# A change to a kernel

A Trainium2 kernel in Tile for eight cores. Each change is traced through the code before it is run; then its result is given, and at the end why.

## The inputs

From the reference program:

~~~python
kernel_name = 'mk_vit_tower_cls_d1_tok_img1024_r4_2f946e'
~~~

The reference program's inputs, by name, type and shape, before any split over the cores:

~~~text
x: bfloat16 [64, 3, 96, 96]
cls_tok: bfloat16 [1, 1, 256]
L0_tok_W: bfloat16 [768, 256]
L0_tok_b: bfloat16 [256]
L0_attn_norm1_w: bfloat16 [256]
L0_attn_norm1_b: bfloat16 [256]
L0_attn_wq: bfloat16 [256, 256]
L0_attn_bq: bfloat16 [256]
L0_attn_wk: bfloat16 [256, 256]
L0_attn_bk: bfloat16 [256]
L0_attn_wv: bfloat16 [256, 256]
L0_attn_bv: bfloat16 [256]
L0_attn_wg: bfloat16 [256, 256]
L0_attn_bg: bfloat16 [256]
L0_attn_wo: bfloat16 [256, 256]
L0_attn_bo: bfloat16 [256]
L0_attn_gn_w: bfloat16 [256]
L0_attn_gn_b: bfloat16 [256]
L0_attn_norm2_w: bfloat16 [256]
L0_attn_norm2_b: bfloat16 [256]
L0_attn_w_in: bfloat16 [256, 1364]
L0_attn_b_in: bfloat16 [1364]
L0_attn_w_out: bfloat16 [682, 256]
L0_attn_b_out: bfloat16 [256]
L0_ffn_gate_w: bfloat16 [64, 256]
L0_ffn_gate_bias: bfloat16 [64]
L0_ffn_eg_w: bfloat16 [64, 128, 256]
L0_ffn_eu_w: bfloat16 [64, 128, 256]
L0_ffn_ed_w: bfloat16 [64, 256, 128]
L0_ffn_sg_w: bfloat16 [256, 256]
L0_ffn_su_w: bfloat16 [256, 256]
L0_ffn_sd_w: bfloat16 [256, 256]
~~~

## The kernel

This version passes the check below. Parts that the changes do not touch are left out, as marked.

~~~python
import numpy as np
from concourse import bass, mybir
BF, F16, F32 = mybir.dt.bfloat16, mybir.dt.float16, mybir.dt.float32
ACT = mybir.ActivationFunctionType
ALU = mybir.AluOpType
AX = mybir.AxisListType
EPS = 1e-5
TILES = [(0, 111), (112, 111), (224, 74)]
FCH = [(j * 128, min(128, 682 - j * 128)) for j in range(6)]
T = 298
def input_shard_spec():
    ax = ("core_a", "core_b", "hbm")
    return {"x": (ax, None, None, None), "L0_ffn_eg_w": (ax, None, None), "L0_ffn_eu_w": (ax, None, None),
            "L0_ffn_ed_w": (ax, None, None)}
def _consts():
# ... lines 16 to 24 left out
        for ch in range(2):
# ... lines 26 to 31 left out
    par = np.zeros((128, 2), np.float32)
# ... lines 33 to 47 left out
    blob = np.concatenate([raw(ident, bf), raw(ident, np.float16), raw(lists, bf), raw(indp, bf), raw(fl, np.float32)], 1)
    return dict(blob=blob.view(bf), D=D.reshape(128, -1).astype(np.float16))
def kernel(tc, ins, outs):
    nc = tc.nc
    out = outs[0]
    C = {k: nc.inline_tensor(v, name="cst_" + k) for k, v in _consts().items()}
# ... lines 54 to 57 left out
    with ExitStack() as es:
        cp = es.enter_context(tc.tile_pool(name="const", bufs=1))
        sp = es.enter_context(tc.tile_pool(name="work", bufs=1))
        dp = es.enter_context(tc.tile_pool(name="dram", bufs=1, space=bass.MemoryType.DRAM))
        def load(eng, shape, src, name, dt=BF):
            t = cp.tile(shape, dt, name=name)
            eng.dma_start(out=t[:], in_=src)
            return t
        epst = cp.tile([128, 2], F32, name="epst")
        nc.vector.memset(epst[:, 0:1], EPS)
        nc.vector.memset(epst[:, 1:2], EPS * EPS)
        zero = cp.tile([128, 256], BF, name="zero")
        nc.vector.memset(zero[:], 0.0)
# ... lines 71 to 88 stand in the diff
        row = 0
        for k in ["norm1_w", "norm1_b", "bq", "bk", "bg"]:
            nc.gpsimd.dma_start(out=vecs[row:row + 2, 0, :], in_=w[k].rearrange("(a p) -> a p", p=128))
            VI[k] = row
            row += 2
        row = 0
        for k in ["gn_w", "gn_b", "norm2_w", "norm2_b"]:
            nc.gpsimd.dma_start(out=vecs[row:row + 2, 1, :], in_=w[k].rearrange("(a p) -> a p", p=128))
            VI[k] = 32 + row
            row += 2
        for k, off in (("bu", 0), ("bgg", 682)):
            nc.gpsimd.dma_start(out=vecs[row:row + 5, 1, :], in_=w["b_in"][off:off + 640].rearrange("(a p) -> a p", p=128))
            nc.gpsimd.dma_start(out=vecs[row + 5:row + 6, 1, 0:42], in_=w["b_in"][off + 640:off + 682][None, :])
            VI[k] = 32 + row
            row += 6
        rows = cp.tile([1, 3, 256], BF, name="rows")
        W = {}
        for k in ["wq", "wk", "wg", "wv"]:
            W[k] = load(nc.sync, [128, 2, 256], w[k].rearrange("(k p) e -> p k e", p=128), k)
        nc.sync.dma_start(out=rows[:, 0, :], in_=w["bv"][None, :])
        wen = cp.tile([128, 8, 3, 256], BF, name="wen", tag="big")
        for a, b in ((0, 2), (2, 8)):
            nc.sync.dma_start(out=wen[:, a:b, 0, :], in_=w["eg_w"][a:b].rearrange("l i h -> i l h"))
            nc.sync.dma_start(out=wen[:, a:b, 1, :], in_=w["eu_w"][a:b].rearrange("l i h -> i l h"))
            nc.sync.dma_start(out=wen[:, a:b, 2, :], in_=w["ed_w"][a:b].rearrange("l (p k) i -> p l (k i)", k=2))
        Dm = load(nc.sync, [128, 4, 444], C["D"][:, :].rearrange("p (r f) -> p r f", r=4), "Dm", F16)
        W["wo"] = load(nc.sync, [128, 2, 256], w["wo"].rearrange("(k p) e -> p k e", p=128), "wo")
        nc.sync.dma_start(out=rows[:, 1, :], in_=w["bo"][None, :])
        w_in = load(nc.sync, [128, 2, 1364], w["w_in"].rearrange("(k p) e -> p k e", p=128), "w_in")
        w_out = cp.tile([128, 6, 256], BF, name="w_out")
        nc.sync.dma_start(out=w_out[:, 0:5, :], in_=w["w_out"][0:640, :].rearrange("(k p) e -> p k e", p=128))
        nc.sync.dma_start(out=w_out[0:42, 5, :], in_=w["w_out"][640:682, :])
        nc.sync.dma_start(out=rows[:, 2, :], in_=w["b_out"][None, :])
        gw = load(nc.sync, [64, 256], w["gate_w"][:, :], "gw")
        gbias = cp.tile([128, 64], BF, name="gbias")
        nc.sync.dma_start(out=gbias[:], in_=w["gate_bias"][None, :].broadcast_to([128, 64]))
        wsn = cp.tile([128, 2, 3, 256], BF, name="wsn")
        nc.sync.dma_start(out=wsn[:, :, 0, :], in_=w["sg_w"].rearrange("(c p) h -> p c h", p=128))
        nc.sync.dma_start(out=wsn[:, :, 1, :], in_=w["su_w"].rearrange("(c p) h -> p c h", p=128))
        for c in range(2):
            nc.sync.dma_start(out=wsn[:, c, 2, :].rearrange("p (k i) -> p k i", k=2),
                              in_=w["sd_w"][:, c * 128:c * 128 + 128].rearrange("(p k) i -> p k i", k=2))
        pinned = cp.tile([1, 1], F32, name="pinned")
        onesr = cp.tile([1, 128], BF, name="onesr")
# ... lines 133 to 139 stand in the diff
                tc.tile_pool(name="wk", bufs=2) as wk:
            def padded(name, width=T):
                t = sp.tile([128, 2, width], F16, name=name)
                nc.gpsimd.memset(t[:, :, 111:112], 0.0)
                nc.gpsimd.memset(t[:, :, 223:224], 0.0)
# ... lines 145 to 152 stand in the diff
            comb = sp.tile([128, 3, 64], F16, name="comb")
            nc.gpsimd.memset(comb[:], 0.0)
            onec = cp.tile([128, 1], F16, name="onec")
            nc.gpsimd.memset(onec[:], 1.0)
            lst = sp.tile([1, 72], I32, name="lst")
            nc.gpsimd.memset(lst[:], 0)
            wsT = sp.tile([128, 2, 6, 128], BF, name="wsT")
            weT = sp.tile([128, 8, 6, 128], BF, name="weT")
            wall = dp.tile([8, 8, 128, 768], BF, name="wall")
            mvs = [sp.tile([128, 3, 2], F32, name=f"mv{i}") for i in range(2)]
            for t in mvs:
                nc.vector.memset(t[:], 1.0)
            vec = [None, None]
            def rsqrt(dst, src, tmp):
                nc.vector.tensor_scalar(dst.bitcast(I32), src.bitcast(I32), -0.5, float(0x5F3759DF), op0=ALU.mult, op1=ALU.add)
                for _ in range(2):
                    nc.vector.scalar_tensor_tensor(tmp, dst, -0.5, dst, op0=ALU.mult, op1=ALU.mult)
                    nc.vector.tensor_tensor(tmp, tmp, src, op=ALU.mult)
                    nc.vector.scalar_tensor_tensor(dst, tmp, 1.5, dst, op0=ALU.add, op1=ALU.mult)
            def prep(src, dst, tag, e1, e2):
                wp = (psS if tag[0] == "S" else ps).tile([128, 6, 128], BF, tag=tag, name="wp")
                sv = src.rearrange("p a f -> p (a f)")
                for b in range(6):
                    nc.tensor.transpose(wp[:, b, :], sv[:, b * 128:b * 128 + 128], identb[:])
                e1(dst[:, 0:4], wp[:, 0:4])
                e2(dst[:, 4:6].rearrange("p a f -> p (a f)").rearrange("p (h k) -> p k h", k=2), wp[:, 4:6])
            ac, vc = nc.scalar.copy, nc.vector.tensor_copy
            es2 = es.enter_context(ExitStack())
            cc = es2.enter_context(tc.collective(replica_groups=[list(range(8))], shared_outs=[wall[:]], sems=1))
            (recv,) = cc.sems
# ... lines 183 to 196 stand in the diff
                vec[a] = cp.tile([128, 32], F32, name=f"vec{a}")
# ... lines 198 to 205 stand in the diff
            h = [sp.tile([128, 256], F32, name=f"h{i}") for i in range(3)]
            x0 = [sp.tile([128, 256], F32, name=f"x0{i}") for i in range(3)]
            def patch(c):
                vc(xr[:, c], xs[:, c].rearrange("p py (gw px) -> p gw py px", px=16))
                pp = ps.tile([128, 6, 96], BF, tag="A", name="pA")
                for g in range(6):
                    nc.tensor.transpose(pp[:, g, :], xr[:, c, g].rearrange("p py px -> p (py px)"), identb[0:96, 0:96])
# ... lines 213 to 313 stand in the diff
            def scores(i):
                t0, n = TILES[i]
                for r in range(4):
                    s = psS.tile([128, 4, 111], F32, tag=f"S{r}", name="sps")
                    for ch in range(2):
                        for j in range(2):
                            nc.tensor.matmul(s[:n, ch * 2 + j, :n], kT[j][r * 32:r * 32 + 32, ch, t0:t0 + n],
                                             qT[r * 32:r * 32 + 32, ch, t0:t0 + n], start=True, stop=True)
                    sps[i, r] = s
            def mask(i, r):
                n = TILES[i][1]
                q3 = lambda a: a.rearrange("p (a q) -> p a q", a=4)[:, :, :n]
                src = sps[i, r][:n, :, :n]
                if r % 2:
                    raw = wk.tile([128, 444], F16, tag="raw")
                    ac(q3(raw[:n]), src)
                    src = q3(raw[:n])
                nc.vector.tensor_tensor(q3(sTp[i % 2][:n, r, 0:444]), src, q3(Dm[:n, r, :]), op=ALU.mult)
            def av(i):
                n = TILES[i][1]
                rp = rps[i] = ps.tile([128, 256], F32, tag="B", name="pB")
                for hd in range(16):
                    ch, r, j = hd // 8, (hd % 8) // 2, hd % 2
                    c0 = (ch * 2 + j) * 111
                    nc.tensor.matmul(rp[:, hd * 16:hd * 16 + 16], sTp[i % 2][:n, r, c0:c0 + 128], vs[i][:n, hd * 16:hd * 16 + 16],
                                     start=True, stop=True)
                sq = sqs[i] = wk.tile([128, 256], F32, tag="sq", name="sq")
                nc.scalar.activation(sq[:n], rp[:n], ACT.Square, scale=0.25)
            def red(i):
                n = TILES[i][1]
                var = vars_[i] = wk.tile([128, 16], F32, tag="var", name="var")
                nc.vector.tensor_reduce(var[:n], sqs[i][:n].rearrange("p (h d) -> p h d", d=16), AX.X, ALU.add)
                nc.scalar.activation(var[:n], var[:n], ACT.Sqrt, bias=epst[:n, 0:1])
            def gnm(i):
                n = TILES[i][1]
                var = vars_[i]
                nc.vector.reciprocal(var[:n], var[:n])
                gn = gns[i] = wk.tile([128, 256], F16, tag="z", name="gn")
                nc.vector.tensor_tensor(gn[:n].rearrange("p (h d) -> p h d", d=16), rps[i][:n].rearrange("p (h d) -> p h d", d=16),
                                        var[:n].unsqueeze(2).broadcast_to([n, 16, 16]), op=ALU.mult)
                tps[i] = tr2(gn, n)
# ... lines 355 to 361 stand in the diff
                    nc.tensor.matmul(ap_[:n], gateb[:, ch, t0:t0 + n], W["wo"][:, ch, :], start=False, stop=False)
                for ch in range(2):
                    nc.tensor.matmul(ap_[:n], mT[:, ch, :n], W["wo"][:, ch, :], start=False, stop=ch == 1)
            def ln2a(i):
                n = TILES[i][1]
                x1 = x1s[i] = wk.tile([128, 256], F32, tag="x1", name="x1")
                nc.vector.tensor_tensor(x1[:n], aps[i][:n], x0[i][:n], op=ALU.add)
                rr[i] = sp.tile([128, 256], F32, name=f"r1{i}")
                nc.gpsimd.tensor_tensor(rr[i][:n], x1[:n], h[i][:n], op=ALU.add)
                hi[i] = sp.tile([128, 256], F16, name=f"hi{i}")
                lo[i] = sp.tile([128, 256], F16, name=f"lo{i}")
                nc.gpsimd.tensor_copy(hi[i][:n], rr[i][:n])
                nc.gpsimd.tensor_tensor(lo[i][:n], rr[i][:n], hi[i][:n], op=ALU.subtract)
                st = wk.tile([128, 6], F32, tag="st")
                mv = wk.tile([128, 2], F32, tag="mv")
                rs = wk.tile([128, 1], F32, tag="rs")
                nc.vector.bn_stats(st[:n], x1[:n])
                nc.vector.bn_aggr(mv[:n], st[:n])
                nc.scalar.activation(rs[:n], mv[:n, 1:2], ACT.Sqrt, bias=epst[:n, 0:1])
                if i == 2:
                    pin(ACT.Silu, rs[0:1, 0:1])
                return mv, rs
# ... lines 384 to 398 stand in the diff
            mask(1, 1)
            red(0)
            mask(1, 2)
            gnm(0)
# ... lines 403 to 408 stand in the diff
            red(1)
            mask(2, 1)
# ... lines 411 to 442 stand in the diff
                gp = ps.tile([128, T], F32, tag="B", name="pB")
                for k in range(2):
                    nc.tensor.matmul(up[:fn], w_in[:, k, f0:f0 + fn], x2T[:, k, :], start=k == 0, stop=k == 1)
                for k in range(2):
                    nc.tensor.matmul(gp[:fn], w_in[:, k, 682 + f0:682 + f0 + fn], x2T[:, k, :], start=k == 0, stop=k == 1)
                s = wk.tile([128, T], F16, tag="s")
                nc.scalar.activation(s[:fn], up[:fn], ACT.Silu, bias=V("bu", j)[:fn])
                f = wk.tile([128, T], F16, tag="f")
                nc.vector.scalar_tensor_tensor(f[:fn], gp[:fn], V("bgg", j)[:fn], s[:fn], op0=ALU.add, op1=ALU.mult)
                if j > 0:
                    ffn_down(j - 1, fl)
                if j == 1:
                    gps = psS.tile([128, 2, 64], BF, tag="S3", name="gps")
# ... lines 456 to 495 stand in the diff
                for k in range(2):
                    nc.tensor.matmul(gp[:], wg(k), xT[:, k, 0:T], start=k == 0, stop=k == 1)
                for k in range(2):
                    nc.tensor.matmul(up[:], wg(2 + k), xT[:, k, 0:T], start=k == 0, stop=k == 1)
                s = wk.tile([128, T], F16, tag="s", name="s")
                nc.scalar.activation(s[:], gp[:], ACT.Silu)
                return s, up
            def down(m, wd, last=False):
                for i, (t0, n) in enumerate(TILES):
                    nc.tensor.matmul(yp[i][:n], m[:, t0:t0 + n], wd, start=False, stop=last, skip_group_check=True)
            sc = sp.tile([128, 3, 64], F32, name="sc")
            nc.scalar.activation(sc[:], lp[:], ACT.Tanh, scale=0.5)
            sh = gu(lambda b: wsT[:, 0, b, :])
            nc.vector.scalar_tensor_tensor(sc[:], sc[:], 0.5, gb32[:].unsqueeze(1).broadcast_to([128, 3, 64]), op0=ALU.mult, op1=ALU.add)
            gs = sp.tile([128, 3, 8], F32, name="gs")
            s4 = sc[:].rearrange("p t (g e) -> p (t g) e", e=8)
            nc.vector.tensor_reduce(gs[:].rearrange("p t g -> p (t g)"), s4, AX.X, ALU.max)
            m8 = sp.tile([128, 3, 8], F32, name="m8")
            for i in range(3):
                nc.vector.max(m8[:, i], gs[:, i])
            nc.vector.tensor_tensor(gs[:], gs[:], m8[:, :, 3:4].broadcast_to([128, 3, 8]), op=ALU.is_ge)
            nc.vector.tensor_tensor(s4, s4, gs[:].rearrange("p t g -> p (t g)").unsqueeze(2).broadcast_to([128, 24, 8]), op=ALU.mult)
            t8 = sp.tile([128, 3, 8], F32, name="t8")
# ... lines 519 to 552 stand in the diff
            vc(lst[:, 4:68], lp_[:])
            vc(lst[:, 0:1], t4[0:1, 1:2])
# ... lines 555 to 561 stand in the diff
                if c:
                    s, up = gu(lambda b: wsT[:, 1, b, :])
                m = wk.tile([128, T], F16, tag="ms", name="ms")
                nc.vector.tensor_tensor(m[:], up[:], s[:], op=ALU.mult)
                ms.append(m)
            for c in range(2):
# ... lines 568 to 575 stand in the diff
            SP = [ENG.SP]
            total = nc.values_load(lst[0:1, 0:1], min_val=1, max_val=64, skip_runtime_bounds_check_because=why)
            def chunk(c, ids):
                if c % 2 == 0:
                    _, ids = nc.values_load_multi_w_load_instructions(lst[0:1, 4 + 2 * c:8 + 2 * c], engines=SP, min_val=0, max_val=63,
# ... lines 581 to 591 stand in the diff
                return ids
            def nest(c, ids):
                ids = chunk(c, ids)
                def end():
                    for k in (2 * c, 2 * c + 1):
                        down(mm[k % 4], wsl[k % NS][:, 512:768], last=k % 2 == 1)
                if c == 31:
# ... lines 599 to 606 left out
            for i, (t0, n) in enumerate(TILES):
                (ac if i == 1 else vc)(fin[i][:n], yp[i][:n])
            es2.close()
        every = [cp.tile([128, 8, 256], BF, name=f"every{i}") for i in range(3)]
        ov = out.rearrange("(r i) n d -> (i n) r d", r=8)
        with tc.collective(replica_groups=[list(range(8))], shared_outs=[e[:] for e in every], sems=3) as c2:
            for i, (t0, n) in enumerate(TILES):
                c2.remote_dma_broadcast_einops(every[i][:n], fin[i][:n], remote_sem=c2.sems[i], repeat="R p f -> S p R f")
            for i, (t0, n) in enumerate(TILES):
                c2.wait_inc(c2.sems[i], 16, acquire=[every[i][:n]])
        for i, (t0, n) in enumerate(TILES):
            (nc.sync, nc.scalar, nc.sync)[i].dma_start(out=ov[i * 111:i * 111 + n], in_=every[i][:n])
~~~

## The check

Each version is built for the chip and then run in the instruction-level simulator with its race detector on. The run must end, and the outputs must be finite and agree with the reference within bounds. A version can fail by a data race, a semaphore race, a deadlock, NaN or inf, wrong values, a read of memory that it has not written, or a refusal by the build. The simulator fills memory that was never written with NaN and refuses most reads of bytes that still belong to an earlier tile. Tile gives a tile its slot at its first write; tiles of one tag take their slots in the order in which the code first writes them, while other ready work may be reordered; a deadlock over slots is found when the kernel is built.

## Change 1, to the kernel above

~~~diff
--- before.py
+++ after.py
@@ -71,18 +71,19 @@
         xs = cp.tile([96, 3, 8, 96], BF, name="xs", tag="xs")
         xv = w["x"].rearrange("b c (g py) w -> c b g (py w)", py=8)
         blob = cp.tile([128, 634], BF, name="blob")
-        nc.scalar.dma_start(out=blob[:, 0:634], in_=C["blob"][:, :])
         tokw = cp.tile([128, 6, 256], BF, name="tokw")
         tv = w["tok_W"].rearrange("(k p) e -> p k e", p=128)
         for c in range(3):
             nc.sync.dma_start(out=xs[:, c].rearrange("p py w -> p (py w)"), in_=xv[c])
+            if c == 0:
+                nc.sync.dma_start(out=blob[:, 0:634], in_=C["blob"][:, :])
         nc.sync.dma_start(out=tokw[:], in_=tv)
         identb, identh = blob[:, 0:128], blob[:, 128:256].bitcast(F16)
         lists, ind = blob[0:64, 256:386], blob[0:2, 386:498]
         iot, par = blob[0:64, 498:628].bitcast(F32), blob[:, 628:632].bitcast(F32)
         clsb = cp.tile([2, 256], BF, name="clsb")
-        nc.scalar.dma_start(out=clsb[0:1, :], in_=w["cls_tok"].rearrange("a b e -> (a b) e"))
-        nc.scalar.dma_start(out=clsb[1:2, :], in_=w["tok_b"][None, :])
+        nc.sync.dma_start(out=clsb[0:1, :], in_=w["cls_tok"].rearrange("a b e -> (a b) e"))
+        nc.sync.dma_start(out=clsb[1:2, :], in_=w["tok_b"][None, :])
         vecs = cp.tile([32, 2, 128], BF, name="vecs")
         nc.gpsimd.memset(vecs[:], 0.0)
         VI = {}
@@ -133,7 +134,7 @@
         nc.gpsimd.memset(onesr[:], 1.0)
         def pin(func, dep):
             nc.scalar.activation(pinned[:], dep, func, bias=epst[0:1, 0:1], scale=0.0)
-        pin(ACT.Silu, epst[0:1, 0:1])
+        pin(ACT.Sqrt, epst[0:1, 0:1])
         V = lambda k, j=0: vec[VI[k] // 32][:, VI[k] % 32 + j:VI[k] % 32 + j + 1]
         with tc.tile_pool(name="psA", bufs=2, space=bass.MemoryType.PSUM) as ps, \
                 tc.tile_pool(name="psS", bufs=1, space=bass.MemoryType.PSUM) as psS, \
@@ -145,8 +146,7 @@
                 return t
             pT = sp.tile([128, 6, 8, 37], BF, name="pT")
             nc.vector.memset(pT[:, :, :, 0:1], 0.0)
-            xnT, x2T, xT = padded("xnT"), padded("x2T"), padded("xT", 352)
-            nc.gpsimd.memset(xT[:, :, T:352], 0.0)
+            xnT, x2T, xT = padded("xnT"), padded("x2T"), padded("xT")
             sTp = [cp.tile([128, 4, 462], F16, name="sT0"), sp.tile([128, 4, 462], F16, name="sT1")]
             for t in sTp:
                 nc.gpsimd.memset(t[:, :, 444:462], 0.0)
@@ -183,14 +183,17 @@
             def send(pc):
                 cc.remote_dma_broadcast_einops(wall[:, 2 * pc:2 * pc + 2], weT[:, 2 * pc:2 * pc + 2].rearrange("p l a f -> p l (a f)"),
                                                remote_sem=recv, repeat="R p l f -> S R l p f")
-            def tr2(z, n, dst_tag="A"):
-                tp = ps.tile([128, 2, 112], F16, tag=dst_tag, name="p" + dst_tag)
+            def tr2(z, n):
+                tp = [ps.tile([128, 112], F16, tag="AB"[ch], name="p" + "AB"[ch]) for ch in range(2)]
                 for ch in range(2):
-                    nc.tensor.transpose(tp[:, ch, :n], z[:n, ch * 128:(ch + 1) * 128], identh[0:n, 0:n])
+                    nc.tensor.transpose(tp[ch][:, :n], z[:n, ch * 128:(ch + 1) * 128], identh[0:n, 0:n])
                 return tp
+            def warm(k):
+                for _ in range(k):
+                    nc.tensor.matmul(dummy[:], zero[:, 0:128], zero[:], start=True, stop=True)
             def affine(tp, n, t0, dst, kw, kb):
-                nc.scalar.activation(dst[:, 0, t0:t0 + n], tp[:, 0, :n], ACT.Identity, bias=V(kb, 0), scale=V(kw, 0))
-                nc.vector.tensor_scalar(dst[:, 1, t0:t0 + n], tp[:, 1, :n], V(kw, 1), V(kb, 1), op0=ALU.mult, op1=ALU.add)
+                nc.scalar.activation(dst[:, 0, t0:t0 + n], tp[0][:, :n], ACT.Identity, bias=V(kb, 0), scale=V(kw, 0))
+                nc.vector.tensor_scalar(dst[:, 1, t0:t0 + n], tp[1][:, :n], V(kw, 1), V(kb, 1), op0=ALU.mult, op1=ALU.add)
             def vec_prep(a):
                 vps = ps.tile([128, 32], BF, tag="A", name="pA")
                 nc.tensor.transpose(vps[:], vecs[:, a], identb[0:32, 0:32])
@@ -198,8 +201,7 @@
                 vc(vec[a][:], vps[:])
             man = es2.enter_context(tc.manual_schedule(engines={ENG.PE, ENG.DVE, ENG.Activation}))
             dummy = psS.tile([128, 256], F32, tag="S3", name="dummy")
-            for _ in range(8):
-                nc.tensor.matmul(dummy[:], zero[:, 0:128], zero[:], start=True, stop=True)
+            warm(11)
             xr = sp.tile([96, 3, 6, 8, 16], BF, name="xr")
             hp = [psS.tile([128, 256], F32, tag=f"S{i}", name=f"hp{i}") for i in range(3)]
             pv = pT[:].rearrange("p k b t -> p k (b t)")
@@ -213,101 +215,111 @@
                 for half in range(2):
                     dst = pT[:, c * 2 + half, :, 1:37].rearrange("p b (gh gw) -> p gw b gh", gw=6)
                     src = pp[:].rearrange("p gw (b gh ph) -> p ph gw b gh", b=8, gh=6)[:, half]
-                    (vc if half else ac)(dst, src)
+                    (vc if c == 1 else ac)(dst, src)
             def embed(i, kc):
                 t0, n = TILES[i]
                 nc.tensor.matmul(hp[i][:n], pv[:, kc, i * 111:i * 111 + n], tokw[:, kc, :], start=kc == 0, stop=False)
             patch(0)
+            warm(2)
             patch(1)
-            for kc in (0, 1):
+            warm(2)
+            patch(2)
+            for kc in range(4):
                 for i in range(3):
                     embed(i, kc)
-            patch(2)
-            for kc in (2, 3):
-                for i in range(3):
-                    embed(i, kc)
-            rs1 = sp.tile([128, 2, 3], F32, name="rs1")
-            ve1 = sp.tile([128, 2, 3], F32, name="ve1")
-            tm1 = sp.tile([128, 2, 3], F32, name="tm1")
-            nm1 = sp.tile([128, 3], F32, name="nm1")
+            wvc = cp.tile([128, 2, 256], F16, name="wvc")
+            mwv = cp.tile([128, 32], F32, name="mwv")
+            bvc = cp.tile([1, 256], F16, name="bvc")
+            mbv = cp.tile([1, 16], F32, name="mbv")
+            wv3 = W["wv"][:].rearrange("p k (h d) -> p (k h) d", d=16)
+            bv3 = rows[:, 0, :].rearrange("p (h d) -> p h d", d=16)
+            nc.vector.tensor_reduce(mwv[:], wv3, AX.X, ALU.add)
+            nc.vector.scalar_tensor_tensor(wvc[:].rearrange("p k (h d) -> p (k h) d", d=16), mwv[:].unsqueeze(2).broadcast_to([128, 32, 16]),
+                                           -1.0 / 16, wv3, op0=ALU.mult, op1=ALU.add)
+            rsx = [sp.tile([128, 1], F32, name=f"rsx{i}") for i in range(3)]
+            mv1, zs, rz = [], [], []
             for i, (t0, n) in enumerate(TILES):
                 embed(i, 4)
                 embed(i, 5)
                 nc.tensor.matmul(hp[i][:n], ind[:, :n], clsb[:], start=False, stop=True)
                 st = wk.tile([128, 6], F32, tag="st")
+                mv = sp.tile([128, 2], F32, name=f"mvx{i}")
+                r2 = sp.tile([128, 1], F32, name=f"rsz{i}")
                 nc.vector.bn_stats(st[:n], hp[i][:n])
-                nc.vector.bn_aggr(mvs[0][:n, i], st[:n])
-            nc.vector.tensor_scalar(ve1[:, 0], mvs[0][:, :, 1], EPS, None, op0=ALU.add)
-            nc.vector.tensor_scalar(ve1[:, 1], mvs[0][:, :, 1], 1.0 + EPS, EPS * EPS, op0=ALU.mult, op1=ALU.add)
-            rsqrt(rs1[:], ve1[:], tm1[:])
-            nc.vector.scalar_tensor_tensor(nm1[:], mvs[0][:, :, 0], -1.0, rs1[:, 1], op0=ALU.mult, op1=ALU.mult)
+                nc.vector.bn_aggr(mv[:n], st[:n])
+                nc.scalar.activation(r2[:n], mv[:n, 1:2], ACT.Sqrt, bias=epst[:n, 1:2], scale=1.0 + EPS)
+                nc.scalar.activation(rsx[i][:n], mv[:n, 1:2], ACT.Sqrt, bias=epst[:n, 0:1])
+                mv1.append(mv)
+                rz.append(r2)
+            def ln1z(i):
+                n = TILES[i][1]
+                nc.vector.reciprocal(rz[i][:n], rz[i][:n])
+                z = wk.tile([128, 256], F16, tag="z", name="z")
+                nc.vector.tensor_scalar(z[:n], hp[i][:n], mv1[i][:n, 0:1], rz[i][:n], op0=ALU.subtract, op1=ALU.mult)
+                return tr2(z, n)
+            tp0 = ln1z(0)
             vec_prep(0)
-            for i, (t0, n) in enumerate(TILES):
-                z = wk.tile([128, 256], F16, tag="z")
-                if i == 1:
-                    nc.vector.tensor_scalar(z[:n], hp[i][:n], mvs[0][:n, i, 0:1], rs1[:n, 1, i:i + 1], op0=ALU.subtract, op1=ALU.mult)
-                else:
-                    nc.scalar.activation(z[:n], hp[i][:n], ACT.Identity, bias=nm1[:n, i:i + 1], scale=rs1[:n, 1, i:i + 1])
-                tp = tr2(z, n)
-                affine(tp, n, t0, xnT, "norm1_w", "norm1_b")
-            wvc = cp.tile([128, 2, 256], F16, name="wvc")
-            mwv = cp.tile([128, 32], F32, name="mwv")
-            bvc = cp.tile([1, 256], F16, name="bvc")
-            mbv = cp.tile([1, 16], F32, name="mbv")
+            ac(h[0][:TILES[0][1]], hp[0][:TILES[0][1]])
+            tp1 = ln1z(1)
+            affine(tp0, TILES[0][1], TILES[0][0], xnT, "norm1_w", "norm1_b")
+            tp2 = ln1z(2)
+            ac(h[1][:TILES[1][1]], hp[1][:TILES[1][1]])
+            affine(tp1, TILES[1][1], TILES[1][0], xnT, "norm1_w", "norm1_b")
+            affine(tp2, TILES[2][1], TILES[2][0], xnT, "norm1_w", "norm1_b")
+            ac(h[2][:TILES[2][1]], hp[2][:TILES[2][1]])
+            for i, (t0, n) in enumerate(TILES):
+                nc.vector.reciprocal(rsx[i][:n], rsx[i][:n])
+                nc.gpsimd.tensor_scalar(x0[i][:n], h[i][:n], mv1[i][:n, 0:1], rsx[i][:n], op0=ALU.subtract, op1=ALU.mult)
             bkm = cp.tile([128, 2], F32, name="bkm")
+            bkm0 = cp.tile([128, 2], F32, name="bkm0")
+            nc.gpsimd.tensor_scalar(bkm0[:], vec[0][:, VI["bk"]:VI["bk"] + 2], par[:, 0:1], None, op0=ALU.mult)
             qT = sp.tile([128, 2, T], F16, name="qT")
             kT = [sp.tile([128, 2, T], F16, name=f"kT{j}") for j in range(2)]
             gate = sp.tile([128, 2, T], F16, name="gate")
             gatew = sp.tile([128, 2, T], F16, name="gatew")
             gateb = sp.tile([128, 2, T], F16, name="gateb")
-            def pr(wm, ch):
-                p = ps.tile([128, T], F32, tag="B", name="pB")
+            def pr(wm, ch, tag):
+                p = ps.tile([128, T], F32, tag=tag, name="p" + tag)
                 for k in range(2):
                     nc.tensor.matmul(p[:], W[wm][:, k, ch * 128:ch * 128 + 128], xnT[:, k, :], start=k == 0, stop=k == 1)
                 return p
+            def vproj(i, tag, e):
+                t0, n = TILES[i]
+                vp = ps.tile([128, 256], F32, tag=tag, name="p" + tag)
+                for k in range(2):
+                    nc.tensor.matmul(vp[:n], xnT[:, k, t0:t0 + n], wvc[:, k, :], start=k == 0, stop=False)
+                nc.tensor.matmul(vp[:n], onesr[:, :n], bvc[:], start=False, stop=True)
+                v = sp.tile([128, 256], F16, name=f"v{i}")
+                e(v[:n], vp[:n])
+                return v
             nc.vector.tensor_scalar(bkm[:], vec[0][:, VI["bk"]:VI["bk"] + 2], par[:, 1:2], None, op0=ALU.mult)
-            for ch in range(2):
-                p = pr("wq", ch)
-                nc.scalar.activation(qT[:, ch, :], p[:], ACT.Identity, bias=V("bq", ch))
-                p = pr("wk", ch)
-                nc.vector.tensor_scalar(kT[0][:, ch, :], p[:], V("bk", ch), par[:, 0:1], op0=ALU.add, op1=ALU.mult)
-                nc.scalar.activation(kT[1][:, ch, :], p[:], ACT.Identity, bias=bkm[:, ch:ch + 1], scale=par[:, 1:2])
-            for i, (t0, n) in enumerate(TILES):
-                (vc if i == 1 else ac)(h[i][:n], hp[i][:n])
-                nc.gpsimd.tensor_scalar(x0[i][:n], h[i][:n], mvs[0][:n, i, 0:1], rs1[:n, 0, i:i + 1], op0=ALU.subtract, op1=ALU.mult)
-            wv3 = W["wv"][:].rearrange("p k (h d) -> p (k h) d", d=16)
-            bv3 = rows[:, 0, :].rearrange("p (h d) -> p h d", d=16)
-            def centre():
-                nc.vector.tensor_reduce(mwv[:], wv3, AX.X, ALU.add)
-                nc.vector.scalar_tensor_tensor(wvc[:].rearrange("p k (h d) -> p (k h) d", d=16), mwv[:].unsqueeze(2).broadcast_to([128, 32, 16]),
-                                               -1.0 / 16, wv3, op0=ALU.mult, op1=ALU.add)
-                nc.vector.tensor_reduce(mbv[:], bv3, AX.X, ALU.add)
-                nc.vector.scalar_tensor_tensor(bvc[:].rearrange("p (h d) -> p h d", d=16), mbv[:].unsqueeze(2).broadcast_to([1, 16, 16]),
-                                               -1.0 / 16, bv3, op0=ALU.mult, op1=ALU.add)
-            centre()
+            nc.vector.tensor_reduce(mbv[:], bv3, AX.X, ALU.add)
+            nc.vector.scalar_tensor_tensor(bvc[:].rearrange("p (h d) -> p h d", d=16), mbv[:].unsqueeze(2).broadcast_to([1, 16, 16]),
+                                           -1.0 / 16, bv3, op0=ALU.mult, op1=ALU.add)
+            p = pr("wq", 0, "A")
+            nc.scalar.activation(qT[:, 0, :], p[:], ACT.Identity, bias=V("bq", 0))
+            p = pr("wk", 0, "B")
+            for j in range(2):
+                nc.vector.tensor_scalar(kT[j][:, 0, :], p[:], V("bk", 0), par[:, j:j + 1], op0=ALU.add, op1=ALU.mult)
+            p = pr("wk", 1, "A")
+            nc.scalar.activation(kT[0][:, 1, :], p[:], ACT.Identity, bias=bkm0[:, 1:2], scale=par[:, 0:1])
+            nc.scalar.activation(kT[1][:, 1, :], p[:], ACT.Identity, bias=bkm[:, 1:2], scale=par[:, 1:2])
+            p = pr("wq", 1, "B")
+            nc.vector.tensor_scalar(qT[:, 1, :], p[:], V("bq", 1), None, op0=ALU.add)
+            pin(ACT.Silu, kT[1][0:1, 1, 0:1])
+            prep(wen[:, 0], weT[:, 0], "S3", vc, vc)
+            g0 = pr("wg", 0, "A")
+            g1 = pr("wg", 1, "B")
+            vs = [vproj(0, "A", vc)]
+            nc.scalar.activation(gate[:, 0, :], g0[:], ACT.Silu, bias=V("bg", 0))
+            vs.append(vproj(1, "B", vc))
+            nc.scalar.activation(gate[:, 1, :], g1[:], ACT.Silu, bias=V("bg", 1))
+            vs.append(vproj(2, "A", ac))
+            prep(wen[:, 1], weT[:, 1], "B", ac, ac)
+            send(0)
             vec_prep(1)
-            vs = []
-            for i, (t0, n) in enumerate(TILES):
-                vp = ps.tile([128, 256], F32, tag="B", name="pB")
-                nc.tensor.matmul(vp[:n], onesr[:, :n], bvc[:], start=True, stop=False)
-                for k in range(2):
-                    nc.tensor.matmul(vp[:n], xnT[:, k, t0:t0 + n], wvc[:, k, :], start=False, stop=k == 1)
-                v = sp.tile([128, 256], F16, name=f"v{i}")
-                (ac if i == 1 else vc)(v[:n], vp[:n])
-                vs.append(v)
-            prep(wen[:, 0], weT[:, 0], "A", ac, vc)
-            prep(wen[:, 1], weT[:, 1], "A", vc, ac)
-            send(0)
-            for ch in range(2):
-                p = pr("wg", ch)
-                nc.scalar.activation(gate[:, ch, :], p[:], ACT.Silu, bias=V("bg", ch))
             for ch in range(2):
                 nc.gpsimd.tensor_scalar(gateb[:, ch, :], gate[:, ch, :], V("gn_b", ch), None, op0=ALU.mult)
-                nc.scalar.activation(gatew[:, ch, :], gate[:, ch, :], ACT.Copy, scale=V("gn_w", ch))
-            prep(wen[:, 2], weT[:, 2], "A", vc, ac)
-            prep(wen[:, 3], weT[:, 3], "A", ac, vc)
-            send(1)
-            pin(ACT.Sqrt, gatew[0:1, 1, 0:1])
             rr, hi, lo = [None] * 3, [None] * 3, [None] * 3
             rps, vars_, gns, x1s, aps, tps, sqs, mTs = ({} for _ in range(8))
             sps = {}
@@ -355,7 +367,8 @@
             def mTf(i):
                 t0, n = TILES[i]
                 mT = wk.tile([128, 2, 111], F16, tag="mT")
-                nc.vector.tensor_tensor(mT[:, :, :n], tps[i][:, :, :n], gatew[:, :, t0:t0 + n], op=ALU.mult)
+                for ch in range(2):
+                    nc.vector.tensor_tensor(mT[:, ch, :n], tps[i][ch][:, :n], gatew[:, ch, t0:t0 + n], op=ALU.mult)
                 ap_ = aps[i] = ps.tile([128, 256], F32, tag="B", name="pB")
                 nc.tensor.matmul(ap_[:n], onesr[:, :n], rows[:, 1, :], start=True, stop=False)
                 for ch in range(2):
@@ -384,15 +397,24 @@
             def ln2b(i, mv, rs):
                 t0, n = TILES[i]
                 nc.vector.reciprocal(rs[:n], rs[:n])
-                z = wk.tile([128, 256], F16, tag="z")
-                nc.vector.tensor_scalar(z[:n], x1s[i][:n], mv[:n, 0:1], rs[:n], op0=ALU.subtract, op1=ALU.mult)
+                z = wk.tile([128, 256], F16, tag="z2", name="z2")
+                if i == 2:
+                    nc.vector.tensor_scalar(z[:n], x1s[i][:n], mv[:n, 0:1], rs[:n], op0=ALU.subtract, op1=ALU.mult)
+                else:
+                    nm = wk.tile([128, 1], F32, tag="nm")
+                    nc.vector.scalar_tensor_tensor(nm[:n], mv[:n, 0:1], -1.0, rs[:n], op0=ALU.mult, op1=ALU.mult)
+                    nc.scalar.activation(z[:n], x1s[i][:n], ACT.Identity, bias=nm[:n], scale=rs[:n])
                 tps[i] = tr2(z, n)
             def ln2c(i):
                 t0, n = TILES[i]
                 affine(tps[i], n, t0, x2T, "norm2_w", "norm2_b")
             scores(0)
-            for r in (1, 0, 3, 2):
+            for r in (0, 1, 2, 3):
                 mask(0, r)
+            for ch in range(2):
+                nc.scalar.activation(gatew[:, ch, :], gate[:, ch, :], ACT.Copy, scale=V("gn_w", ch))
+            pin(ACT.Sqrt, gatew[0:1, 1, 0:1])
+            prep(wen[:, 2], weT[:, 2], "A", ac, ac)
             scores(1)
             av(0)
             mask(1, 0)
@@ -403,6 +425,8 @@
             mask(1, 3)
             mTf(0)
             scores(2)
+            prep(wen[:, 3], weT[:, 3], "A", ac, ac)
+            send(1)
             av(1)
             m0 = ln2a(0)
             mask(2, 0)
@@ -411,32 +435,42 @@
             ln2b(0, *m0)
             gnm(1)
             mask(2, 2)
+            mTf(1)
+            mask(2, 3)
             ln2c(0)
-            mask(2, 3)
-            mTf(1)
+            m1 = ln2a(1)
             av(2)
-            m1 = ln2a(1)
+            prep(wen[:, 4], weT[:, 4], "S0", ac, ac)
+            ln2b(1, *m1)
             red(2)
-            ln2b(1, *m1)
             gnm(2)
-            ln2c(1)
             mTf(2)
-            prep(wen[:, 4], weT[:, 4], "S0", ac, ac)
-            m2 = ln2a(2)
             prep(wen[:, 5], weT[:, 5], "S1", ac, ac)
             send(2)
+            ln2c(1)
+            m2 = ln2a(2)
+            prep(wen[:, 6], weT[:, 6], "S2", vc, vc)
+            yp = [psS.tile([128, 256], F32, tag=f"S{i}", name=f"y{i}") for i in range(3)]
+            def res(i):
+                t0, n = TILES[i]
+                first = i < 2
+                nc.tensor.matmul(yp[i][:n], onesr[:, :n], rows[:, 2, :], start=first, stop=False, skip_group_check=True)
+                for part in (hi, lo):
+                    nc.tensor.matmul(yp[i][:n], identh[0:n, 0:n], part[i][:n], start=False, stop=False, skip_group_check=True)
+            dummy = psS.tile([128, 256], F32, tag="S3", name="dummy2")
+            warm(6)
+            res(0)
+            res(1)
             ln2b(2, *m2)
+            warm(4)
             ln2c(2)
             gT = cp.tile([128, 2, 64], BF, name="gT")
             gb32 = cp.tile([128, 64], F32, name="gb32")
             nc.gpsimd.tensor_scalar(gb32[:], gbias[:], 0.5, None, op0=ALU.add)
-            yp = [psS.tile([128, 256], F32, tag=f"S{i}", name=f"y{i}") for i in range(3)]
-            for i, (t0, n) in enumerate(TILES):
-                nc.tensor.matmul(yp[i][:n], onesr[:, :n], rows[:, 2, :], start=True, stop=False)
             def ffn_down(j, f):
                 fn = FCH[j][1]
                 for i, (t0, n) in enumerate(TILES):
-                    nc.tensor.matmul(yp[i][:n], f[:fn, t0:t0 + n], w_out[:fn, j, :], start=False, stop=j == 5)
+                    nc.tensor.matmul(yp[i][:n], f[:fn, t0:t0 + n], w_out[:fn, j, :], start=j == 0 and i == 2, stop=j == 5, skip_group_check=True)
             fl = None
             for j, (f0, fn) in enumerate(FCH):
                 up = ps.tile([128, T], F32, tag="A", name="pA")
@@ -456,40 +490,48 @@
                     for ch in range(2):
                         nc.tensor.transpose(gps[:, ch, :], gw[:, ch * 128:(ch + 1) * 128], identb[0:64, 0:64])
                     vc(gT[:], gps[:])
-                if j in (2, 3):
-                    prep(wen[:, j + 4], weT[:, j + 4], "S3", vc, ac)
-                if j == 3:
+                if j == 2:
+                    prep(wen[:, 7], weT[:, 7], "S3", ac, ac)
                     send(3)
-                if j in (4, 5):
-                    prep(wsn[:, j - 4], wsT[:, j - 4], "S3", vc, ac)
+                if j == 4:
+                    res(2)
+                if j == 5:
+                    pin(ACT.Sqrt, s[0:1, 0:1])
                 fl = f
-            for i, (t0, n) in enumerate(TILES):
-                for part in (hi, lo):
-                    nc.tensor.matmul(yp[i][:n], identh[0:n, 0:n], part[i][:n], start=False, stop=False)
             ffn_down(5, fl)
-            ve3 = sp.tile([128, 3], F32, name="ve3")
-            rs3 = sp.tile([128, 3], F32, name="rs3")
-            tm3 = sp.tile([128, 3], F32, name="tm3")
-            nm3 = sp.tile([128, 3], F32, name="nm3")
+            lp = psS.tile([128, 3, 64], F32, tag="S3", name="lp")
+            nc.vector.memset(lp[:], 0.0)
+            mv3, rs3 = [], []
             for i, (t0, n) in enumerate(TILES):
                 st = wk.tile([128, 6], F32, tag="st")
+                mv = sp.tile([128, 2], F32, name=f"mvy{i}")
+                rs = sp.tile([128, 1], F32, name=f"rsy{i}")
                 nc.vector.bn_stats(st[:n], yp[i][:n])
-                nc.vector.bn_aggr(mvs[1][:n, i], st[:n])
-            nc.vector.tensor_scalar(ve3[:], mvs[1][:, :, 1], EPS, None, op0=ALU.add)
-            rsqrt(rs3[:], ve3[:], tm3[:])
-            nc.vector.scalar_tensor_tensor(nm3[:], mvs[1][:, :, 0], -1.0, rs3[:], op0=ALU.mult, op1=ALU.mult)
-            lp = psS.tile([128, 3, 64], F32, tag="S3", name="lp")
-            for i, (t0, n) in enumerate(TILES):
-                z = wk.tile([128, 256], F16, tag="z")
-                if i == 1:
-                    nc.vector.tensor_scalar(z[:n], yp[i][:n], mvs[1][:n, i, 0:1], rs3[:n, i:i + 1], op0=ALU.subtract, op1=ALU.mult)
-                else:
-                    nc.scalar.activation(z[:n], yp[i][:n], ACT.Identity, bias=nm3[:n, i:i + 1], scale=rs3[:n, i:i + 1])
-                tp = tr2(z, n, "AB"[i % 2])
-                (ac if i == 1 else vc)(xT[:, :, t0:t0 + n], tp[:, :, :n])
-            for i, (t0, n) in enumerate(TILES):
+                nc.vector.bn_aggr(mv[:n], st[:n])
+                nc.scalar.activation(rs[:n], mv[:n, 1:2], ACT.Sqrt, bias=epst[:n, 0:1])
+                mv3.append(mv)
+                rs3.append(rs)
+            pin(ACT.Silu, rs3[2][0:1, 0:1])
+            def ln3z(i):
+                n = TILES[i][1]
+                nc.vector.reciprocal(rs3[i][:n], rs3[i][:n])
+                z = wk.tile([128, 256], F16, tag="z", name="z")
+                nc.vector.tensor_scalar(z[:n], yp[i][:n], mv3[i][:n, 0:1], rs3[i][:n], op0=ALU.subtract, op1=ALU.mult)
+                return tr2(z, n)
+            def ln3t(i, tp):
+                t0, n = TILES[i]
+                vc(xT[:, 0, t0:t0 + n], tp[0][:, :n])
+                ac(xT[:, 1, t0:t0 + n], tp[1][:, :n])
                 for ch in range(2):
-                    nc.tensor.matmul(lp[:, i, :], xT[:, ch, t0:t0 + 128], gT[:, ch, :], start=ch == 0, stop=ch == 1)
+                    nc.tensor.matmul(lp[:n, i, :], xT[:, ch, t0:t0 + n], gT[:, ch, :], start=ch == 0, stop=ch == 1)
+            tp0 = ln3z(0)
+            tp1 = ln3z(1)
+            ln3t(0, tp0)
+            tp2 = ln3z(2)
+            ln3t(1, tp1)
+            ln3t(2, tp2)
+            for c in range(2):
+                prep(wsn[:, c], wsT[:, c], "AB"[c], ac, ac)
             def gu(wg):
                 gp = ps.tile([128, T], F32, tag="A", name="pA")
                 up = ps.tile([128, T], F32, tag="B", name="pB")
@@ -519,34 +561,34 @@
             for i in range(3):
                 nc.vector.max(t8[:, i], sc[:, i])
             sm = sp.tile([128, 3], F32, name="sm")
+            cw = sp.tile([128, 3, 64], F16, name="cw")
+            nc.vector.tensor_tensor(cw[:], sc[:], t8[:, :, 5:6].broadcast_to([128, 3, 64]), op=ALU.is_ge)
             nc.vector.tensor_reduce(sm[:], t8[:, :, 0:6], AX.X, ALU.add)
+            nc.vector.tensor_tensor(sc[:], sc[:], cw[:], op=ALU.mult)
             nc.vector.tensor_scalar(sm[:], sm[:], 1e-8, None, op0=ALU.add)
-            nc.vector.reciprocal(sm[:], sm[:])
-            cw = sp.tile([128, 3, 64], F32, name="cw")
-            nc.vector.tensor_tensor(cw[:], sc[:], t8[:, :, 5:6].broadcast_to([128, 3, 64]), op=ALU.is_ge)
-            nc.vector.tensor_tensor(sc[:], sc[:], sm[:].unsqueeze(2).broadcast_to([128, 3, 64]), op=ALU.mult)
-            nc.vector.tensor_tensor(comb[:], sc[:], cw[:], op=ALU.mult)
             cnt = ps.tile([64, 4], F32, tag="A", name="pA")
             for i, (t0, n) in enumerate(TILES):
-                nc.tensor.matmul(cnt[:, 0:1], comb[:n, i, :], onec[:n], start=i == 0, stop=i == 2)
-            ctp = psS.tile([64, T], F16, tag="S3", name="ctp")
-            for i, (t0, n) in enumerate(TILES):
-                m = min(112, T - t0)
-                nc.tensor.transpose(ctp[:, t0:t0 + m], comb[:m, i, :], identh[0:m, 0:m])
+                nc.tensor.matmul(cnt[:, 0:1], cw[:n, i, :], onec[:n], start=i == 0, stop=i == 2)
             used = sp.tile([64, 1], BF, name="used")
             usedf = sp.tile([64, 1], F32, name="usedf")
             nc.vector.tensor_scalar(used[:], cnt[:, 0:1], 0.0, None, op0=ALU.is_gt)
-            nc.vector.tensor_scalar(usedf[:], cnt[:, 0:1], 0.0, None, op0=ALU.is_gt)
-            combT = sp.tile([64, T], F16, name="combT")
-            ac(combT[:], ctp[:])
+            nc.vector.reciprocal(sm[:], sm[:])
             cq = ps.tile([64, 4], F32, tag="B", name="pB")
             nc.tensor.matmul(cq[:, 0:1], lists[:, 0:64], used[:], start=True, stop=True)
             nc.tensor.matmul(cq[:, 1:2], lists[:, 64:128], used[:], start=True, stop=True)
+            nc.vector.tensor_tensor(comb[:], sc[:], sm[:].unsqueeze(2).broadcast_to([128, 3, 64]), op=ALU.mult)
+            vc(usedf[:], used[:])
+            ctp = psS.tile([64, T], F16, tag="S3", name="ctp")
+            for i, (t0, n) in enumerate(TILES):
+                m = min(112, T - t0)
+                nc.tensor.transpose(ctp[:, t0:t0 + m], comb[:m, i, :], identh[0:m, 0:m])
+            combT = sp.tile([64, T], F16, name="combT")
+            ac(combT[:], ctp[:])
             t4 = sp.tile([64, 2], F32, name="t4")
             vc(t4[:], cq[:, 0:2])
             oneh = sp.tile([64, 64], F16, name="oneh")
             nc.vector.tensor_scalar(oneh[:], iot[:, 0:64], t4[:, 0:1], usedf[:], op0=ALU.is_equal, op1=ALU.mult)
-            lp_ = ps.tile([1, 64], F32, tag="A", name="pA")
+            lp_ = ps.tile([1, 64], F32, tag="B", name="pB")
             nc.tensor.matmul(lp_[:], lists[:, 128:129], oneh[:], start=True, stop=True)
             csp = psS.tile([64, T], F32, tag="S3", name="csp")
             nc.tensor.matmul(csp[:], oneh[:], combT[:], start=True, stop=True)
@@ -555,7 +597,9 @@
             combS = sp.tile([64, T], F16, name="combS")
             ac(combS[:], csp[:])
             combD = dp.tile([64, T], F16, name="combD")
-            nc.scalar.dma_start(out=combD[:], in_=combS[:])
+            nc.sync.dma_start(out=combD[:], in_=combS[:])
+            NS, NB = 12, 4
+            cbs = [sp.tile([128, T], F16, name=f"cb{j}") for j in range(NS + NB)]
             ms = []
             s, up = sh
             for c in range(2):
@@ -568,8 +612,11 @@
                 down(ms[c], wsT[:, c, 4:6, :].rearrange("p a f -> p (a f)"))
             cc.wait_inc(recv, 64, acquire=[wall[:]])
             mm = [sp.tile([128, T], F16, name=f"mm{j}") for j in range(4)]
-            NS = 12
-            cbs = [sp.tile([128, T], F16, name=f"cb{j}") for j in range(NS)]
+            for k in range(NB):
+                cbp = ps.tile([128, T], F32, tag="AB"[k % 2], name="p" + "AB"[k % 2])
+                nc.tensor.matmul(cbp[:], oneh[:, k:k + 1].broadcast_to([64, 128]), combT[:], start=True, stop=True)
+                ac(cbs[NS + k][:], cbp[:])
+            cbk = lambda k: cbs[NS + k] if k < NB else cbs[k % NS]
             wsl = [sp.tile([128, 768], BF, name=f"wsl{j}") for j in range(NS)]
             wflat = wall[:].rearrange("r l p f -> (r l) p f")
             why = "the list holds numbers of experts, 0 to 63, and their count is 1 to 64"
@@ -581,11 +628,12 @@
                                                                       skip_runtime_bounds_check_because=why)
                 for k in (2 * c, 2 * c + 1):
                     nc.sync.dma_start(out=wsl[k % NS][:], in_=wflat[bass.ds(ids[k % 4], 1)].rearrange("e p f -> (e p) f"))
-                    nc.sync.dma_start(out=cbs[k % NS][:], in_=combD[k:k + 1, :].broadcast_to([128, T]))
+                    if k >= NB:
+                        nc.sync.dma_start(out=cbk(k)[:], in_=combD[k:k + 1, :].broadcast_to([128, T]))
                 for k in (2 * c, 2 * c + 1):
                     s, up = gu(lambda b: wsl[k % NS][:, b * 128:b * 128 + 128])
                     uc = wk.tile([128, T], F16, tag="uc", name="uc")
-                    nc.vector.tensor_tensor(uc[:], s[:], cbs[k % NS][:], op=ALU.mult)
+                    nc.vector.tensor_tensor(uc[:], s[:], cbk(k)[:], op=ALU.mult)
                     if k >= 2:
                         down(mm[(k - 2) % 4], wsl[(k - 2) % NS][:, 512:768])
                     nc.vector.tensor_tensor(mm[k % 4][:], up[:], uc[:], op=ALU.mult)
~~~

### Trace

1. Hunks in order.
- Loads: `blob` and `clsb` move from the scalar to the sync queue.
- First `pin` becomes Sqrt. `xT` narrows from 352 to 298 columns and loses one memset.
- `tr2` returns two tiles [128,112] F16, tags A and B. `warm(k)` writes `dummy` (S3). `affine` takes the pair.
- Embedding: all patches first; rsqrt replaced by ACT Sqrt plus DVE reciprocal; new `mvx`, `rsz`, `rsx`; `wvc`/`bvc` moved up; `pr` and `vproj` take tags A/B; `bkm0` new.
- Attention: mask order, `gatew` later, preps moved, `z2` and `nm` tags.
- Residual: `res(i)` seeds `yp[0]`, `yp[1]` early; `yp[2]` starts in `ffn_down`.
- LN3: `lp` gets a memset and `[:n]` matmuls; `wsn` preps move to A/B.
- Routing: `cw` F16, counts from `cw`, `lp_` on tag B.
- Experts: `cbs` grows to 16; the first four come from a broadcast matmul.

2. PSUM space. Pool `ps` has A and B with bufs=2, 4 banks; `psS` has S0 to S3, 4 banks; 8 in all. The largest tile is `wp`, 6*128*2 = 1536 B, within one 2 KiB bank. No tag is added. SBUF grows by four `cb` tiles of 596 B, two `z2` slots of 512 B and small columns, less 216 B of `xT` and 384 B of `cw`; the growth is small.

3. Can A/B slots deadlock in LN1? PE, DVE and ACT run in written order. `ln1z(0)` takes A and B; `vec_prep(0)` takes the other A and is read at once by `vc(vec[a][:], vps[:])`. `ln1z(1)` then needs an A. If that is `vec_prep`'s slot, it is free. If it is `tp0`'s, PE waits on `affine(tp0...)`; that ACT/DVE work needs only `tp0` and `vec[0]`, both from earlier PE work. `ln1z(2)` comes after `affine(tp0)` in the text. No cycle either way.

4. Projections: wq0 A, wk0 B, wk1 A, wq1 B, g0 A, g1 B, v0 A, v1 B, v2 A. v2 needs g0's or v0's slot: g0 is read by `gate[:, 0, :]` before it, v0 by `vc`. `prep(wen[:, 1]...,"B")` follows gate 1, which reads g1. `vec_prep(1)` takes A after v0's read. All releases precede their claims.

5. Attention, tag B, middle part: rp0; gnm(0) transposes (rp0 live, the slot of wen 1 is read out); aps0 (rp0 was read by `gnm(0)`); rp1 (tps0 was read in `mTf(0)`); ln2b(0) transposes (aps0 was read by `ln2a(0)`); gnm(1) transposes (rp1 was read just before by the `gn` multiply); aps1 while ln2b(0)'s pair is still live. The free one is tps1, read by the two DVE multiplies of `mTf(1)` just above the matmul. Waiting for ln2b(0)'s slot instead would mean waiting for `ln2c(0)`, which depends on earlier PE work and on `mask(2, 3)`, whose scores were already issued. rp2 follows `ln2c(0)`. Round 2 repeats the pattern: ln2b(1) claims aps1's slot after `ln2a(1)`, gnm(2) claims rp2's, aps2 claims tps2's. Tag A has only one pair held across another, so two slots suffice.

6. S tags. S0: scores(2), prep 4, `y0`; mask(2,0) precedes prep 4, and its ACT copies precede `res(0)`. S1 likewise with prep 5. S2: prep 6 read by `vc, vc`, then `y2`. S3: `dummy2` after mask(2,3), gps, prep 7, `lp`, `ctp`, `csp`, each read before the next. `warm(4)` is the last use of `dummy2`, before gps. Rebinding `dummy` reaches `warm` by closure.

7. Does `yp` accumulate rightly? `res(0)`, `res(1)` open with `start=first`, true; then hi and lo with start=False; `ffn_down(0)` uses `start=j == 0 and i == 2`, so tiles 0 and 1 add. Tile 2 is opened by `ffn_down(0)`, called in trip j=1; `res(2)` in trip j=4 has start=False and adds the bias row, hi and lo. Trip 5 calls `ffn_down(4)`, and the tail adds `ffn_down(5)` with stop. Each `y` tile has its own bank, so no start clears a neighbour's bits. hi/lo for all tiles come from `ln2a`, written before their uses. `bn_stats` of LN3 follows the last addition: same sum as before.

8. LN1 values: `Sqrt((1+EPS)*var + EPS*EPS)` then reciprocal equals the former second row of `ve1`; `rsx` equals the first. `epst` columns hold EPS and EPS². All reads are `[:n]` of rows written. The GpSimd `x0` reads `h`, `mv1`, `rsx`, all SBUF, so PSUM stays untouched by it.

9. kT: `bkm0` is bk*par0 and ACT computes par0*p + bkm0, equal to (p+bk)*par0. `gatew` is written before `mTf(0)`, its first reader. `bvc` is written before the first `vproj`. In `vproj` the one-row matmul now closes the group with stop=True; the first k carries start.

10. Narrow `xT`: are unwritten columns read? `ln3t` reads t0:t0+n, and `gu` reads 0:298: 0-110, 112-222, 224-297 from copies, 111 and 223 from the memsets in `padded`. `lp` rows n..127 are read by Tanh; `nc.vector.memset(lp[:], 0.0)` writes them as fp32, which VectorE may write to PSUM. By the Trainium skill on PSUM, start clears bits and not data, so those rows stay 0. Each of the three `lp` groups closes before the next starts, so cleared bits harm none.

11. LN2 in ACT form: nm = -mean*rs, z = x*rs + nm. Correct. The odd transpose width 111 spills a zero into column 111 of a 112-wide tile, inside the tile, and is not read.

12. Router: `cw` is taken before sc is multiplied, `t8` too. (sc*cw)/sm equals the old (sc/sm)*cw up to rounding. Counting `cw` instead of `comb` can only mark the same experts or extra ones with zero weight. `usedf` copies 0/1 from `used`. `cnt` closes before its read. `lp_` on B: slots hold `sh`'s up and `cq`; `cq` is read by `vc(t4...)`, on which `oneh` and then `lp_` depend. The `sh` up tile is not needed to be free. The second `gu` comes after `ms[0]` is formed.

13. New expert factors: `oneh[:, k:k+1].broadcast_to([64, 128])` as stationary operand, K=64, F16 with F16 `combT`, giving 128 identical rows equal to row k of `csp`. Step 0 is a free-dim step, so the partition rule is kept. `ac(cbs[NS + k]...)` writes indices 12-15; the list has 16. `cbk(0..3)` reads them; k=4 uses slot 4, k=12 slot 0, k=16 slot 4 again, reuse ordered by tracked dependences. When fewer than four experts are used, the columns are zero, finite. `cbp` claims A,B,A,B, each read at once.

14. Sends: preps 0,1 then send(0); 2,3 then send(1); 4,5 then send(2); 6 before the FFN and 7 at j=2, then send(3). Four sends remain; `cc.wait_inc(recv, 64...)` matches 4*16. `wsT` is prepared before the first `gu`. `combD` is written and read on sync; issue order does not give completion order, as the Trainium skill says of DMA, but the DRAM tile is tracked and the load waits on its semaphore.

15. Weighing: no cycle, unwritten read or changed sum was found. The riskiest new access is the early-opened accumulation in `yp`, where only tile 2 is opened by `start=j == 0 and i == 2`; next is the stride-0 stationary operand, whose free-dim step is legal by the printed rules. The left-out If lines at the end cannot be judged. The forecast is a pass.

Verdict before the run: it passes the check (chance of passing: 85 in 100).

### Result

The version passed the check.

## Why change 1 passed

A near version read memory that it had not written, or went out of bounds:

~~~text
concourse.bass_interp.WorkerFailure: Worker process crashed during simulation: 1 (exit code 1), 3 (exit code 1), 5 (exit code 1), 6 (exit code 1)
Worker 1 raised RuntimeError: Attempt to read data for sbuf tensor xT_191 (id: 31) accessed memory that's partially uninitialized
(The other workers' errors are in this exception's `raised`, and on stderr.)
~~~

From that version to this one:

~~~diff
--- before.py
+++ after.py
@@ -147,6 +147,5 @@
             pT = sp.tile([128, 6, 8, 37], BF, name="pT")
             nc.vector.memset(pT[:, :, :, 0:1], 0.0)
-            xnT, x2T, xT = padded("xnT"), padded("x2T"), padded("xT", 352)
-            nc.gpsimd.memset(xT[:, :, T:352], 0.0)
+            xnT, x2T, xT = padded("xnT"), padded("x2T"), padded("xT")
             sTp = [cp.tile([128, 4, 462], F16, name="sT0"), sp.tile([128, 4, 462], F16, name="sT1")]
             for t in sTp:
@@ -502,4 +501,5 @@
             ffn_down(5, fl)
             lp = psS.tile([128, 3, 64], F32, tag="S3", name="lp")
+            nc.vector.memset(lp[:], 0.0)
             mv3, rs3 = [], []
             for i, (t0, n) in enumerate(TILES):
@@ -524,5 +524,5 @@
                 ac(xT[:, 1, t0:t0 + n], tp[1][:, :n])
                 for ch in range(2):
-                    nc.tensor.matmul(lp[:, i, :], xT[:, ch, t0:t0 + 128], gT[:, ch, :], start=ch == 0, stop=ch == 1)
+                    nc.tensor.matmul(lp[:n, i, :], xT[:, ch, t0:t0 + n], gT[:, ch, :], start=ch == 0, stop=ch == 1)
             tp0 = ln3z(0)
             tp1 = ln3z(1)
~~~

It passes because each logit matmul reads only xT columns already written when it is issued. `ln3t` copies tile i, then at once multiplies `xT[:, ch, t0:t0 + n]`: tile 0 reads 0 to 110, tile 1 reads 112 to 222, tile 2 reads 224 to 297.

The near version kept `t0:t0 + 128` inside the same interleaved `ln3t`. Tile 0 then reads 0 to 127. Column 111 comes from the memset in `padded`, but 112 to 127 are written only by `ln3t(1)`, later in the written order. Tile 1 would likewise read 224 to 239 before `ln3t(2)`. The zero tail `T:352` helps tile 2 alone. The message names `xT_191` as "partially uninitialized" but not the instruction; in the written order the first tile 0 matmul is the first to read unwritten columns.

In the kernel before the change the same wide read was safe because a first loop filled all three tiles, and a second loop ran the matmuls.

The narrower `lp[:n, i, :]` leaves rows n to 127 unwritten, yet Tanh reads `lp[:]`. `nc.vector.memset(lp[:], 0.0)` fills them, and a start flag clears bits, not data (the skill page on PSUM). No run that omits only that memset is shown. The deciding rule, no read before a write, comes from the check and the message.

On a chip. No chip run of this version is shown, and a pass in the simulator leaves that open.

The trace in hindsight. The forecast was right. Step 10 decided it: it lists the written columns and closes the unwritten `lp` rows with the memset. It checked `gu`'s 0:298 but never set the logit matmul of each tile against the copies not yet issued, which is what the near version failed on.

Step 9 is false in "`mTf(0)`, its first reader": `pin(ACT.Sqrt, gatew[0:1, 1, 0:1])` reads `gatew` earlier, directly after its writes, so nothing breaks.

Step 2 is false in naming `wp` as the largest PSUM tile: `sps`, [128, 4, 111] in F32, takes 1776 B, still within one 2 KiB bank. Step 5 calls rp0 live at the transposes of `gnm(0)`, but the `gn` multiply that feeds them is its last reader. Step 6 has every S3 tile read before the next, but nothing reads `dummy2`; its slot is free after its last write. Step 8 names the wrong tile: the reciprocals match the rows of the former `rs1`, while `ve1` held the variances before the root. None of these four changes the forecast.

Step 12's "extra ones with zero weight" rests on the marked scores not being negative. Step 15 ranked `yp` and the stride-0 operand as riskiest; the pass settles both for the simulator only.

To carry over. When a copy loop and a matmul loop over tiles are merged, check each matmul's column window against the columns written by that trip, and when its output rows shrink, check who writes the rows that later readers still take.
